# A change to a kernel

A Trainium2 kernel in raw Bass for eight cores. Each change is traced through the code before it is run; then its result is given, and at the end why.

## The inputs

From the reference program:

~~~python
kernel_name = 'mk_decoder_preln_d2_seqx_r8_25a1ff'
~~~

The reference program's inputs, by name, type and shape, before any split over the cores:

~~~text
x: float32 [16, 256, 128]
ctx_1024: float32 [16, 64, 128]
itok_BxSx64_0_2047: int32 [16, 256, 64]
mask_Bx1xSxS2_fk1: float32 [16, 1, 256, 64]
L0_attn_Wkv: float32 [128, 2048]
L0_attn_bkv: float32 [2048]
L0_attn_Wq: float32 [128, 1024]
L0_attn_bq: float32 [1024]
L0_attn_Wp: float32 [1024, 128]
L0_attn_bp: float32 [128]
L0_xattn_W_q: float32 [128, 128]
L0_xattn_W_kv_down: float32 [128, 128]
L0_xattn_W_kv_up: float32 [256, 128]
L0_xattn_W_out: float32 [128, 128]
L0_ffn_ln_scale: float32 [128]
L0_ffn_ln_bias: float32 [128]
L0_ffn_gate_w: float32 [8, 128]
L0_ffn_Wg: float32 [8, 128, 256]
L0_ffn_Wu: float32 [8, 128, 256]
L0_ffn_Wd: float32 [8, 256, 128]
L0_ffn_sWg: float32 [128, 256]
L0_ffn_sWu: float32 [128, 256]
L0_ffn_sWd: float32 [256, 128]
L1_attn_f_in_w: float32 [644, 128]
L1_attn_f_conv_w: float32 [384, 4]
L1_attn_f_conv_b: float32 [384]
L1_attn_f_dt_bias: float32 [4]
L1_attn_f_A_log: float32 [4]
L1_attn_f_Dp: float32 [4]
L1_attn_f_norm_w: float32 [256]
L1_attn_f_out_w: float32 [128, 256]
L1_attn_b_in_w: float32 [644, 128]
L1_attn_b_conv_w: float32 [384, 4]
L1_attn_b_conv_b: float32 [384]
L1_attn_b_dt_bias: float32 [4]
L1_attn_b_A_log: float32 [4]
L1_attn_b_Dp: float32 [4]
L1_attn_b_norm_w: float32 [256]
L1_attn_b_out_w: float32 [128, 256]
L1_xattn_W_q: float32 [128, 1024]
L1_xattn_W_k: float32 [128, 1024]
L1_xattn_W_v: float32 [128, 1024]
L1_xattn_W_o: float32 [1024, 128]
L1_ffn_gate_w: float32 [128, 8]
L1_ffn_gate_b: float32 [8]
L1_ffn_expert_w: float32 [8, 128, 128]
L1_ffn_expert_b: float32 [8, 128]
~~~

## The kernel

This version passes the check below. Parts that the changes do not touch are left out, as marked.

~~~python
from contextlib import ExitStack
import concourse.bass as bass
from concourse import mybir
F32 = mybir.dt.float32
F32R = mybir.dt.float32r
I32 = mybir.dt.int32
BF16 = mybir.dt.bfloat16
ALU = mybir.AluOpType
ACT = mybir.ActivationFunctionType
AX = mybir.AxisListType.X
LN_EXP = "natural_log_exp_and_others"
NCORES = 8
P = 128
BALL, S, D = 16, 256, 128
B = BALL // NCORES
U = S // P
# ... lines 17 to 20 left out
class Scope:
    def __init__(self, nc, stack, prefix, sems):
        self.nc, self.stack, self.prefix, self.sems = nc, stack, prefix, sems
    def sb(self, name, shape, dt=F32):
        return self.stack.enter_context(self.nc.sbuf_tensor(f"{self.prefix}_{name}", shape, dt))
    def ps(self, name, shape, dt=F32):
        return self.stack.enter_context(self.nc.psum_tensor(f"{self.prefix}_{name}", shape, dt))
    def sem(self, name):
        self.sems.append(self.nc.alloc_semaphore(f"{self.prefix}_{name}"))
        return self.sems[-1]
def bcast(ap, n, where):
    return ap.unsqueeze(where).to_broadcast(list(ap.shape[:where]) + [n] + list(ap.shape[where:]))
# ... lines 33 to 36 left out
def keep_busy(pe, out, operand, n):
    for _ in range(n):
        pe.matmul(out, operand, operand, start=True, stop=True)
class NormSems:
    def __init__(self, m):
        self.counted, self.inverted, self.eps_ready = m.sem("counted"), m.sem("inverted"), m.sem("eps_ready")
# ... lines 43 to 46 left out
class Norm:
# ... lines 48 to 57 left out
    def count(self, dve, x, t):
        dve.bn_stats(self.stats[:, t, :], x).then_inc(self.sems.counted, 1)
    def finish(self, dve):
        dve.wait_ge(self.sems.counted, self.base + self.n)
        for t in range(self.n):
            dve.bn_aggr(self.mv[:, t, :], self.stats[:, t, :]).then_inc(self.sems.counted, 1)
    def invert(self, act):
        if self.nth == 1:
            act.wait_ge(self.sems.eps_ready, 1)
        act.wait_ge(self.sems.counted, self.base + 2 * self.n)
        act.activation(self.ln[:, :], self.mv[:, :, 1], ACT.Ln, bias=self.sems.eps[:, 0:1]).then_inc(self.sems.inverted, 1)
        act.wait_ge(self.sems.inverted, 2 * self.nth - 1)
        act.activation(self.rstd[:, :], self.ln[:, :], ACT.Exp, scale=-0.5).then_inc(self.sems.inverted, 1)
# ... lines 71 to 74 left out
class Weights:
# ... lines 76 to 85 left out
    def wait(self, eng, group):
        eng.wait_ge(self.loaded[group], 16 * len(self.groups[group]))
# ... lines 88 to 103 left out
def row_counter(b, m, w, bias):
# ... lines 105 to 109 left out
    step, counted, logged = m.sem("index_step"), m.sem("rows_counted"), m.sem("logged")
    named = count[:, :, :, :].rearrange("p t g r -> p t (g r)")[:, :, 0:K]
    def count_rows(dve):
        w.wait(dve, "idx")
# ... lines 114 to 127 left out
        dve.scalar_tensor_tensor(idx[:, :], groups[:, :], -float(PACK), idx[:, :], ALU.mult, ALU.add).then_inc(step, 1)
        dve.wait_ge(step, 8)
        dve.tensor_scalar(wrap[:, :], idx[:, :], 1.0, float(2**BITS - 1), ALU.is_equal, ALU.mult).then_inc(step, 1)
        dve.tensor_scalar(idx[:, :], idx[:, :], 2.0, float(4**BITS - 1), ALU.is_equal, ALU.mult).then_inc(step, 1)
        dve.wait_ge(step, 10)
# ... lines 133 to 139 stand in the diff
        for g in range(BATCH):
            dve.scalar_tensor_tensor(hits[:, g, :, :].rearrange("p t k -> p (t k)"), groups[:, :], float(BATCH * n + g), unit[:, :],
                                     ALU.is_equal, ALU.mult).then_inc(step, 1)
    def sum_groups(dve, n):
        dve.wait_ge(step, 11 + (BATCH + 1) * n + BATCH)
        dve.tensor_reduce(packed[:, BATCH * n : BATCH * n + BATCH, :], hits[:, :, :, :], AX, ALU.add).then_inc(step, 1)
    def unpack(dve):
# ... lines 147 to 156 left out
        dve.tensor_scalar(log, named, 1.0, None, ALU.max).then_inc(counted, 1)
        dve.tensor_scalar(bias[:, :, :], named, 0.0, NEVER, ALU.is_equal, ALU.mult).then_inc(counted, 1)
    def take_logs(act):
        act.wait_ge(counted, 1)
        act.activation(log, log, ACT.Ln).then_inc(logged, 1)
    def finish_bias(dve):
        dve.wait_ge(logged, 1)
        dve.wait_ge(counted, 2)
        dve.tensor_tensor(bias[:, :, :], bias[:, :, :], log, ALU.add).then_inc(counted, 1)
        dve.wait_ge(counted, 3)
    return count_rows, find_groups, sum_groups, unpack, take_logs, finish_bias, counted
class ExpertHalves:
# ... lines 169 to 184 left out
    def scale_gate(self, dve):
        self.w.wait(dve, "ge")
        dve.tensor_copy(self.lnb_rows[:, :], bcast(self.w["ge_bias"][:, 0], P, 1)).then_inc(self.gate_prep, 1)
# ... lines 188 to 198 left out
    def turn(self, pe, ident, bank, u):
        pe.wait_ge(self.xn_ready, B * u + B)
        for b in range(B):
            mm = pe.transpose(bank[:, P * b : P * b + P], self.xn[:, B * u + b, :], ident[:, :])
        mm.then_inc(self.xn_turned, 1)
    def copy_turned(self, act, bank, u):
        some = slice(B * P * u, B * P * u + B * P)
        act.wait_ge(self.xn_turned, u + 1)
        act.activation(self.xT[:, 0, some], bank[:, 0 : B * P], ACT.Copy).then_inc(self.xT_high, 1)
        act.activation(self.xnT[:, some], bank[:, 0 : B * P], ACT.Copy).then_inc(self.xnT_ready, 1)
# ... lines 209 to 213 left out
    def copy_high(self, act, i):
        n, some = self.parts[i]
        act.activation(self.halves[n][:, 0, some, :], self.raw[n][:, some, :], ACT.Copy).then_inc(self.high, 1)
# ... lines 217 to 220 left out
class CrossContext:
    H, HD = 16, 64
    HP = H // 2
    SCALE = 1.0 / HD**0.5
    def __init__(self, keep, w):
        self.w = w
        self.keyed = keep.sb("keyed", [D, B, self.H, K])
        self.valued = keep.sb("valued", [P, B, self.HP, D])
        self.mask_halves = keep.sb("mask_halves", [P, 2, NT, K], F32R)
        self.ident = keep.sb("ident_rounded", [P, P], F32R)
    def begin(self, m, banks):
        self.blocks = {n: m.sb(f"{n}_blocks", [P, B, self.HP, 2, K]) for n in ("key", "value")}
# ... lines 233 to 236 left out
    def scale_mask(self, pool):
        self.w.wait(pool, "xa")
# ... lines 239 to 244 left out
        pool.tensor_copy(self.ident[:, :], self.w["ident"][:, :]).then_inc(self.mask_low, 1)
    def project(self, pe, which):
        if which == "value":
            pe.wait_ge(self.block_ready, 4)
        else:
            self.w.wait(pe, "xa")
        weight = self.w["xa_wk" if which == "key" else "xa_wv"]
        for c in range(self.HP):
# ... lines 253 to 267 left out
        bank = self.banks[j % 2]
# ... lines 269 to 279 left out
    def copy_folded(self, act, j):
        act.wait_ge(self.fold_mm, j + 1)
        bank = self.banks[j % 2]
        if j < 4:
            op = act.activation(self.keyed[:, :, 4 * j : 4 * j + 4, :].rearrange("p b (c e) k -> p c b (e k)", c=2),
                                bank[:, :].rearrange("p (c b k) -> p c b k", c=2, b=B), ACT.Copy, scale=self.SCALE)
        else:
            b, half = (j - 4) // 2, (j - 4) % 2
            op = act.activation(self.valued[:, b, 4 * half : 4 * half + 4, :], bank[:, :].rearrange("p (c d) -> p c d", d=D), ACT.Copy)
        op.then_inc(self.folded, 1)
class SelfBuffers:
    H, HD = 16, 64
    HP, Q = H // 2, B * H
    PP = P // BALL
    NALL = S // PP
    HT = NALL // U
    def __init__(self, nc, sems):
        H, HP, Q, HT, NALL = self.H, self.HP, self.Q, self.HT, self.NALL
        with ExitStack() as stack:
            m = Scope(nc, stack, "sa", sems)
            with ExitStack() as until_folded:
                folded = Scope(nc, until_folded, "sa", sems)
                self.wqT, self.wkT = folded.sb("wqT", [P, HP, D]), folded.sb("wkT", [P, HP, D])
            self.mh = m.sb("m_heads", [D, 4, 4, D])
            with ExitStack() as until_turned:
                self.xn = Scope(nc, until_turned, "sa", sems).sb("xn", [P, NT, D])
            self.yT = m.sb("yT", [D, U, B, P])
            self.qbias = m.sb("q_bias", [D, H])
            self.one = m.sb("one", [1, P])
            self.idle = m.sb("idle_operand", [P, P])
            self.ccol = m.sb("const_column", [D, 1])
# ... lines 311 to 315 left out
            self.xallT = m.sb("x_all_T", [D, NALL, P])
            self.shifted = m.sb("shifted", [P, 2 * HT, BALL])
            self.rowmax = m.sb("rowmax", [P, 2 * HT])
            self.rowsum = m.sb("rowsum", [P, 2 * HT])
            self.rinv = m.sb("rinv", [P, 2 * HT])
# ... lines 321 to 328 stand in the diff
    def __init__(self, keep):
        self.keys = keep.sb("keys", [P, B, self.H, K])
        self.vals = keep.sb("vals", [P, B, self.HP, self.VW])
        self.cT = keep.sb("cT", [P, B, 2, K])
        self.kT = keep.sb("kT", [P, B, K])
def attentions(nc, block, stack, x, ident, w, sems, own_norm, all_norm, ga_norms, next_norms, bias, sa, gathered, halves, cross):
    H, HD, HP, Q, PP, NALL, HT = sa.H, sa.HD, sa.HP, sa.Q, sa.PP, sa.NALL, sa.HT
    NCH = len(all_norm)
# ... lines 337 to 339 left out
    m = Scope(nc, stack, "sa", sems)
    xall, xallT, xnT, ah, mh, qk, yT = sa.xall, sa.xallT, sa.xnT, sa.ah, sa.mh, sa.qk, sa.yT
    wqT, wkT, one, idle, ccol, qbias = sa.wqT, sa.wkT, sa.one, sa.idle, sa.ccol, sa.qbias
    spread, probsT, shifted, probs = sa.spread, sa.probsT, sa.shifted, sa.probs
    rowmax, rowsum, rinv = sa.rowmax, sa.rowsum, sa.rinv
    oT = qk[:, :, :, :, :].rearrange("d s b h e -> d (s b h e)").rearrange("d (b h s) -> d b h s", b=B, h=H)
    count_rows, find_groups, sum_groups, unpack_counts, take_logs, finish_bias, counted = row_counter(sa.counter, m, w, bias)
    IN = HT // 2
    banks = m.ps("banks", [P, 8, 512])
    psum_bank = [banks[:, n, :] for n in range(8)]
    own_ready, own_turned, own_high, own_low = (m.sem(n) for n in ("own_ready", "own_turned", "own_high", "own_low"))
    a_mm, a_high, a_low, qbias_mm, qbias_ready = (m.sem(n) for n in ("a_mm", "a_high", "a_low", "qbias_mm", "qbias_ready"))
    ccol_mm, ccol_ready, q_mm, q_ready, m_mm, m_ready = (m.sem(n) for n in ("ccol_mm", "ccol_ready", "q_mm", "q_ready", "m_mm", "m_ready"))
    xn_ready, xn_pool, xn_turned, xallT_ready, zeroed = (m.sem(n) for n in ("xn_ready", "xn_pool", "xn_turned", "xallT_ready", "zeroed"))
# ... lines 354 to 360 stand in the diff
    o_banks = [[(0, 1, 2, 3), (6, 7, 4, 0)], [(2, 3, 4, 5), (6, 7, 0, 2)]]
    y_bank, turned_bank = [1, 3], [6, 1]
    Q_BANKS = ((4, 5, 0, 1), (0, 1, 2))
    M_BANKS = (3, 0, 1, 2)
    CCOL_BANK = CTX_BANK = 5
    VAL_BANK = 3
    def q_bank(u, n):
        return psum_bank[Q_BANKS[u][n % len(Q_BANKS[u])]]
    def m_bank(n):
        return psum_bank[M_BANKS[n]]
    def place(h):
        return 2 * (h // 2 // 4) + h % 2, h // 2 % 4
    heads = sorted(range(H), key=place)
    def o_view(u, half, k):
        at = P * u + PP * IN * half
        return oT[:, :, :, at : at + PP * IN].rearrange("d b h (i k e) -> d k (b h) i e", k=PP // 2, e=2)[:, k, :, :, :]
    def o_bank(u, half, k):
        return psum_bank[o_banks[u][half][k]].rearrange("d (i e q) -> d q i e", e=2, q=Q)
    OWN_TILES = 5
    def normalise(eng, n, tiles, ready):
        for g in tiles:
            tile = xall[:, CT * n + g, :]
            all_norm[n].tile(eng, tile, tile, g).then_inc(ready, 1)
    GH, GD, GP, VW = gathered.H, gathered.HD, gathered.HP, gathered.VW
# ... lines 385 to 399 left out
    ps_m, ps_o = psum_bank[2], psum_bank[6]
    ps_ctx = psum_bank[CTX_BANK][:, 0 : B * K].rearrange("p (b k) -> p b k", b=B)
    ps_k = psum_bank[CTX_BANK][:, 128 : 128 + B * K].rearrange("p (b k) -> p b k", b=B)
    ps_v = psum_bank[VAL_BANK][:, 0 : B * D].rearrange("p (b d) -> p b d", b=B)
    halves.begin(g)
    cross.begin(g, [psum_bank[3], psum_bank[7]])
    ctx_mm, ctx_ready, key_mm, key_ready = (g.sem(n) for n in ("ctx_mm", "ctx_ready", "key_mm", "key_ready"))
# ... lines 407 to 414 left out
    def _(sp):
        w.start(sp, "own")
        w.start(sp, "sa_bq")
        for n in range(2):
            half = slice(HP // 2 * n, HP // 2 * n + HP // 2)
# ... lines 420 to 423 left out
        for name in ("sa_vp", "idx", "ga"):
            w.start(sp, name)
        sp.wait_ge(attended, 2)
        for name in ("ge", "xa", "gd", "ss", "te"):
            w.start(sp, name)
    @block.gpsimd
    def _(pool):
# ... lines 431 to 451 stand in the diff
        for b in range(B):
            pool.tensor_tensor(keys[:, b, :, :], bcast(kT[:, b, :], GH, 1), bcast(hmask[:, :], K, 2), ALU.mult).then_inc(keys_ready, 1)
        cross.scale_mask(pool)
    @block.tensor
    def _(pe):
        pe.wait_ge(idle_ready, 1)
        keep_busy(pe, psum_bank[7][:, 0:P], idle[:, :], 14)
        w.wait(pe, "own")
        pe.wait_ge(own_ready, NT)
        for t in range(NT):
            mm = pe.transpose(psum_bank[5][:, P * t : P * t + P], sa.xn[:, t, :], ident[:, :])
        mm.then_inc(own_turned, 1)
        keep_busy(pe, psum_bank[7][:, 0:P], idle[:, :], 4)
        w.wait(pe, "sa_bq")
        bq = w["sa_bq"]
        def fold_queries(half):
            pe.wait_ge(qk_loaded[half], 32)
            for i in range(4):
                for n in (2 * half, 2 * half + 1):
# ... lines 471 to 473 left out
                    mm = pe.matmul(psum_bank[bank][:, P * at : P * at + P], wqT[r : r + HD, c, :], wkT[r : r + HD, c, :], start=True, stop=True)
            mm.then_inc(a_mm, 2)
        def query_bias(some):
            for c in some:
                mm = pe.matmul(psum_bank[6][:, 2 * c : 2 * c + 2], wkT[:, c, :], bq[:, c, :], start=True, stop=True)
# ... lines 479 to 481 left out
        def turn(j):
# ... lines 483 to 486 left out
            if j >= 2:
                pe.wait_ge(xallT_ready, j - 1)
            else:
                pe.wait_ge(qbias_ready, 1)
            for i in range(4):
                mm = pe.transpose(psum_bank[x_bank[j % 2]][:, P * i : P * i + P], xall[:, 4 * j + i, :], ident[:, :])
            mm.then_inc(xn_turned, 1)
        def queries(u, some):
            for n in some:
                at_bank, at = place(heads[n])
                back = len(Q_BANKS[u])
                pe.wait_ge(a_low, at_bank + 1 if u == 0 else 4)
                if u == 0 and n in (2, 3):
                    pe.wait_ge(a_low, n - 1)
                elif n >= back:
                    pe.wait_ge(q_ready, H * u + n - back + 1)
                elif u:
                    pe.wait_ge(q_ready, H)
                product(pe, q_bank(u, n)[:, 0 : B * P], lambda half: ah[:, half, at_bank, at, :],
                        lambda half: xnT[:, half, B * P * u : B * P * u + B * P]).then_inc(q_mm, 1)
        wvT, wp, bv, bp = w["sa_wvT"], w["sa_wp"], w["sa_bv"], w["sa_bp"]
        def fold_values(pair):
            w.wait(pe, "sa_vp")
            pe.wait_ge(a_low, 4)
            pe.wait_ge(q_ready, U * H)
            for i in range(4):
                for n in (2 * pair, 2 * pair + 1):
                    h = heads[4 * n + i]
                    r, c = HD * (h % 2), h // 2
                    at_bank, at = place(h)
# ... lines 517 to 525 stand in the diff
                    for e in range(2):
                        s2, i_all = PP // 2 * (HT * u + i) + k, HT * u + i
                        mm = pe.matmul(psum_bank[s_bank[u]][Q * k : Q * k + Q, BALL * (2 * i + e) : BALL * (2 * i + e) + BALL],
                                       qk[:, s2, :, :, e].rearrange("d b h -> d (b h)"),
                                       xallT[:, i_all, BALL * (2 * k + e) : BALL * (2 * k + e) + BALL],
                                       start=True, stop=True, skip_group_check=True)
            return mm
        pe.wait_ge(own_low, 1)
        for n in range(4):
# ... lines 535 to 545 stand in the diff
        pe.wait_ge(q_ready, H)
        pe.wait_ge(xallT_ready, 4)
        queries(1, [3, 4])
        scores(0, [0, 1, 2])
        queries(1, [5, 6])
        scores(0, [3, 4])
        queries(1, [7, 8])
        scores(0, [5, 6])
        turn(4)
        turn(5)
        queries(1, [9, 10])
        scores(0, [7, 8, 9])
        queries(1, [11, 12])
        scores(0, [10, 11])
        queries(1, [13, 14])
# ... lines 561 to 572 stand in the diff
                if i == 0 and half == 0:
                    pe.wait_ge(probsT_ready, u + 1)
                    if u:
                        pe.wait_ge(o_copied, 7)
                        pe.wait_ge(key_ready, 1)
                        pe.wait_ge(val_ready, 1)
                    else:
                        pe.wait_ge(m_ready, 4)
                if i == 0 and half == 1:
                    pe.wait_ge(o_copied, 8 * u + 1)
                for k in range(4):
                    rows, i_u = slice(2 * BALL * k, 2 * BALL * k + 2 * BALL), IN * half + i
                    mm = pe.matmul(psum_bank[o_banks[u][half][k]][:, 2 * Q * i : 2 * Q * i + 2 * Q], xall[rows, HT * u + i_u, :],
                                   probsT[rows, u, i_u, :], start=True, stop=True)
            if i == IN - 1:
                mm.then_inc(attended, 1)
        def project(u, some):
            pe.wait_ge(o_copied, 2 * 4 * (u + 1))
            y = psum_bank[y_bank[u]][:, 0 : B * P]
            for n in some:
                at_bank, at = place(heads[n])
                mm = pe.matmul(y, mh[:, at_bank, at, :], oT[:, :, heads[n], P * u : P * u + P], start=(n == 0), stop=(n == H - 1))
            if n == H - 1:
                mm.then_inc(projected, 1)
        def turn_y(u):
            pe.wait_ge(y_copied, u + 1)
            for b in range(B):
                mm = pe.transpose(psum_bank[turned_bank[u]][:, D * b : D * b + D], yT[:, u, b, :], ident[:, :])
            mm.then_inc(y_turned, 1)
        def latent():
            w.wait(pe, "ga")
            pe.wait_ge(soft, 8)
            pe.matmul(ps_ctx, w["ga_downT"][:, :], w["ctxT"][:, :], start=True, stop=True).then_inc(ctx_mm, 1)
        def keys_values():
            pe.wait_ge(ctx_ready, 2)
            pe.matmul(ps_k, w["ga_upT"][:, 0:D], cT[:, :, 0, :], start=True, stop=True).then_inc(key_mm, 1)
            for b in range(B):
                mm = pe.matmul(ps_v[:, b, :], cT[:, b, :, :].rearrange("p e k -> p (e k)"), w["ga_upT"][:, D : 2 * D], start=True, stop=True)
            mm.then_inc(val_mm, 1)
        def turn_x(u):
            pe.wait_ge(gxn_ready, B * u + B)
            for b in range(B):
                mm = pe.transpose(ps_m[:, 256 + P * b : 256 + P * b + P], gxn[:, B * u + b, :], ident[:, :])
# ... lines 616 to 621 left out
        def gather_scores(n):
# ... lines 623 to 625 left out
            else:
                pe.wait_ge(o_copied, 4 * 4)
# ... lines 628 to 634 left out
        def turn_probs(n, half):
# ... lines 636 to 641 left out
            for c in range(4 * half, 4 * half + 4):
                mm = pe.transpose(ps_p[:, c, :], gprobs[:, n % 2, P * c : P * c + P], ident[:, :])
# ... lines 644 to 654 left out
        def turn_o(u):
# ... lines 656 to 658 left out
            for b in range(B):
                mm = pe.transpose(ps_m[:, P * b : P * b + P], go[:, b, :], ident[:, :])
            mm.then_inc(o_turned, 1)
        def gather_project(u):
            pe.wait_ge(oT_ready, u + 1)
            for b in range(B):
# ... lines 665 to 676 stand in the diff
                attend(1, 0, range(2 * n - 8, 2 * n - 6))
            if 8 <= n < 12:
                attend(1, 1, range(2 * n - 16, 2 * n - 14))
        for n in range(H):
            project(1, [n])
# ... lines 682 to 721 left out
        halves.turn(pe, ident, psum_bank[4], 0)
# ... lines 723 to 726 left out
        keep_busy(pe, ps_o[:, 0:P], ident[:, :], 10)
        halves.turn(pe, ident, psum_bank[5], 1)
        keep_busy(pe, ps_o[:, 0:P], ident[:, :], 6)
    @block.scalar
    def _(act):
        act.preload_act_table_set(LN_EXP)
        own_norm.invert(act)
        act.wait_ge(own_turned, 1)
        act.activation(xnT[:, 0, :], psum_bank[5], ACT.Copy).then_inc(own_high, 1)
        def copy_a(n):
            act.wait_ge(a_mm, n // 2 * 2 + 2)
# ... lines 738 to 744 stand in the diff
        def copy_queries(u, some):
            for n in some:
                h = heads[n]
                act.wait_ge(q_mm, H * u + n + 1)
                act.activation(qk[:, S // 4 * u : S // 4 * u + S // 4, :, h, :].rearrange("d s b e -> d b s e"),
                               q_bank(u, n)[:, 0 : B * P].rearrange("d (b s e) -> d b s e", b=B, e=2),
                               ACT.Identity, bias=qbias[:, h : h + 1]).then_inc(q_ready, 1)
        def copy_turned(j):
            act.wait_ge(xn_turned, j + 1)
            act.activation(xallT[:, 4 * j : 4 * j + 4, :], psum_bank[x_bank[j % 2]].rearrange("p (i t) -> p i t", t=P),
                           ACT.Copy).then_inc(xallT_ready, 1)
# ... lines 756 to 784 stand in the diff
            act.wait_ge(attended, 2 * u + half + 1)
            for k in some:
                act.activation(o_view(u, half, k), o_bank(u, half, k), ACT.Copy).then_inc(o_copied, 1)
        def copy_y(u):
            act.wait_ge(projected, u + 1)
            act.activation(yT[:, u, :, :], psum_bank[y_bank[u]][:, 0 : B * P].rearrange("d (b s) -> d b s", b=B),
# ... lines 791 to 798 stand in the diff
                act.activation(cT[:, :, e, :], ps_ctx, ACT.Copy).then_inc(ctx_ready, 1)
        def copy_keys():
            act.wait_ge(key_mm, 1)
            act.activation(kT[:, :, :], ps_k, ACT.Copy).then_inc(key_ready, 1)
        def copy_x(u):
            act.wait_ge(gxn_turned, u + 1)
            act.activation(gxnT[:, B * P * u : B * P * u + B * P], ps_m[:, 256:512], ACT.Copy).then_inc(gxnT_ready, 1)
        def copy_gather_queries(u):
            act.wait_ge(gq_mm, u + 1)
            act.activation(qT[:, u, :], ps_m[:, 0 : B * P], ACT.Copy, scale=GSCALE).then_inc(qT_ready, 1)
# ... lines 809 to 813 left out
        def copy_probs(n, half):
            if n >= 2:
                act.wait_ge(gattended, n - 1)
            act.wait_ge(probs_turned, 2 * n + half + 1)
            act.activation(gprobsT[:, n % 2, 4 * half : 4 * half + 4, :], ps_p[:, 4 * half : 4 * half + 4, :], ACT.Copy).then_inc(gprobsT_ready, 1)
        def copy_gathered(u):
            act.wait_ge(o_turned, u + 1)
            act.activation(goT[:, :, :], ps_m[:, 0:256].rearrange("p (b q) -> p b q", b=B), ACT.Copy).then_inc(oT_ready, 1)
# ... lines 822 to 832 stand in the diff
            halves.copy_high(act, i)
        copy_o(1, 1)
        act.wait_ge(ccol_ready, 1)
        copy_y(0)
        ga_norms[0].invert(act)
# ... lines 838 to 843 left out
        ga_norms[1].invert(act)
# ... lines 845 to 866 left out
        next_norms[0].invert(act)
        cross.copy_folded(act, 4)
        cross.copy_folded(act, 5)
        halves.copy_turned(act, psum_bank[4], 0)
# ... lines 871 to 873 left out
        next_norms[1].invert(act)
        halves.copy_turned(act, psum_bank[5], 1)
    @block.vector
    def _(dve):
        w.wait(dve, "own")
# ... lines 879 to 882 left out
        for t in range(NT):
            own_norm.tile(dve, sa.xn[:, t, :], x[:, t, :], t).then_inc(own_ready, 1)
        def statistics(n):
            dve.wait_ge(all_loaded[n], 16)
            for i in range(CT):
                all_norm[n].count(dve, xall[:, CT * n + i, :], i)
            all_norm[n].finish(dve)
        def apply(n):
            all_norm[n].ready(dve)
            normalise(dve, n, range(OWN_TILES), xn_ready)
        def split_a(n):
            dve.wait_ge(a_high, n + 1)
            dve.tensor_tensor(ah[:, 1, n, :, :], psum_bank[n].rearrange("p (c d) -> p c d", d=D), ah[:, 0, n, :, :],
                              ALU.subtract).then_inc(a_low, 1)
        dve.wait_ge(own_high, 1)
        dve.tensor_tensor(xnT[:, 1, :], psum_bank[5], xnT[:, 0, :], ALU.subtract).then_inc(own_low, 1)
# ... lines 899 to 910 left out
        def softmax(u):
            dve.wait_ge(scored, u + 1)
            logits = psum_bank[s_bank[u]].rearrange("p (g t) -> p g t", t=BALL)
            if u:
                dve.wait_ge(soft, 6 * u)
            dve.tensor_reduce(rowmax[:, :], logits, AX, ALU.max).then_inc(soft, 1)
            dve.wait_ge(soft, 6 * u + 1)
            dve.tensor_tensor(shifted[:, :, :], logits, bcast(rowmax[:, :], BALL, 2), ALU.subtract).then_inc(soft, 1)
            dve.wait_ge(exp_ready, u + 1)
            dve.tensor_reduce(rowsum[:, :], probs[:, :, :], AX, ALU.add).then_inc(soft, 1)
# ... lines 921 to 927 stand in the diff
                pick = lambda ap: ap.rearrange("p (i e) t -> p i e t", e=2)[:, :, e, :]
                dve.tensor_tensor(spread[:, :, e, e, :], pick(probs[:, :, :]),
                                  pick(bcast(rinv[:, :], BALL, 2)), ALU.mult).then_inc(soft, 1)
            dve.wait_ge(soft, 6 * u + 6)
            dve.transpose(probsT[:, u, :, :].rearrange("p i (e q) -> p i e q", e=2),
                          spread[:, :, :, :, :].rearrange("p i e f t -> p i e (f t)")).then_inc(probsT_ready, 1)
        def add(u):
            dve.wait_ge(y_turned, u + 1)
            some = slice(B * u, B * u + B)
            dve.tensor_tensor(x[:, some, :], x[:, some, :], psum_bank[turned_bank[u]][:, 0 : B * D].rearrange("p (b d) -> p b d", b=B),
# ... lines 938 to 946 left out
        def take_values():
# ... lines 948 to 950 left out
            dve.tensor_tensor(dst, src, bcast(bcast(pmask[:, :], GD, 2), B * GP, 1), ALU.mult).then_inc(val_ready, 1)
        def shift(n):
# ... lines 953 to 957 left out
            dve.tensor_tensor(glogits[:, :, :], ps_s, bcast(bias[:, n, :], GH, 1), ALU.add).then_inc(logits_ready, 1)
# ... lines 959 to 961 left out
            dve.tensor_tensor(gshifted[:, n % 2, :, :], glogits[:, :, :], bcast(gmax[:, n % 2, :], K, 2),
                              ALU.subtract).then_inc(shifted_ready, 1)
        def divide(n):
# ... lines 965 to 970 left out
            dve.tensor_tensor(go[:, n % B, :].rearrange("p (c e d) -> p c e d", c=GP, e=2), out[:, :, :, 0:GD],
                              bcast(grinv[:, n % 2, :, :], GD, 3), ALU.mult).then_inc(o_ready, 1)
# ... lines 973 to 976 left out
            dve.wait_ge(gx_out, u + 1)
            for b in range(B):
                next_norms[u].count(dve, x[:, B * u + b, :], b)
            next_norms[u].finish(dve)
# ... lines 981 to 989 stand in the diff
        halves.scale_gate(dve)
        for i in range(3):
            halves.subtract(dve, i)
        add(0)
# ... lines 994 to 1013 left out
def gated_experts(nc, block, stack, x, ident, w, sems, norms, next_norms, halves, rows, done):
# ... lines 1015 to 1040 left out
    def _(pe):
# ... lines 1042 to 1050 left out
        def down(e):
            if e == 0:
                w.wait(pe, "gd")
# ... lines 1054 to 1077 left out
        keep_busy(pe, ps_l[:, 0:P], ident[:, :], 14)
        for u in range(U):
            rows.turn(pe, ident, ps_u[0][u], range(B * u, B * u + B))
            keep_busy(pe, ps_l[:, 0:P], ident[:, :], 2)
    @block.scalar
    def _(act):
# ... lines 1084 to 1096 left out
        for u in range(U):
            next_norms[u].invert(act)
# ... lines 1099 to 1101 left out
    def _(dve):
# ... lines 1103 to 1109 left out
        dve.tensor_tensor(g(0), ps_l[:, 0 : NT * E].rearrange("p (t e) -> p t e", e=E), bcast(gs[:, 3, :], E, 2), ALU.mult).then_inc(gated, 1)
        dve.wait_ge(gated, 4)
        dve.tensor_tensor(g(1), g(0), bcast(gbias[:, :], NT, 1), ALU.add).then_inc(gated, 1)
# ... lines 1113 to 1115 left out
        dve.tensor_tensor(g(2), g(1), bcast(gs[:, 4, :], E, 2), ALU.subtract).then_inc(gated, 1)
# ... lines 1117 to 1121 left out
        dve.tensor_tensor(g(4), g(3), bcast(gs[:, 6, :], E, 2), ALU.mult).then_inc(gated, 1)
        dve.wait_ge(gated, 10)
        def choose(n, step):
# ... lines 1125 to 1128 left out
            dve.tensor_tensor(even, left, bcast(top, E, 2), ALU.is_equal).then_inc(gated, 1)
            dve.wait_ge(gated, step + 2)
            dve.tensor_tensor(mark, even, bcast(order[:, :], NT, 1), ALU.mult).then_inc(gated, 1)
# ... lines 1132 to 1134 left out
            dve.tensor_tensor(pick, mark, bcast(first, E, 2), ALU.is_equal).then_inc(gated, 1)
# ... lines 1136 to 1139 left out
        def weigh():
# ... lines 1141 to 1150 left out
            dve.tensor_tensor(weight[:, :, :], g(13), bcast(gs[:, 11, :], E, 2), ALU.mult).then_inc(gated, 1)
# ... lines 1152 to 1194 left out
def put_mask(pe, cross, banks, n):
    for half in range(2):
        for part in range(2):
            pe.matmul(banks[half], cross.ident[:, :], bcast(cross.mask_halves[:, part, n, :], 8, 1), start=(part == 0), stop=False)
def state_space(nc, block, stack, x, ident, w, sems, next_norms, rows, cross, ps_scores):
# ... lines 1200 to 1214 left out
    sc = m.sb("scores", [P, DIRS, NT, P])
# ... lines 1216 to 1269 left out
    def _(pool):
        for d in range(DIRS):
            pool.memset(pad[:, d, :, :, hole(d) : hole(d) + TAPS - 1], 0.0).then_inc(padded, 1)
        w.wait(pool, "ss")
        pool.wait_ge(prep, 9)
        def mask_decays(v, q):
# ... lines 1276 to 1278 left out
            pool.tensor_tensor(an[:, q, :, :], bcast(inclusive(d)[:, :], HEADS, 1), bcast(a[:, d, g, :], P, 2), ALU.mult).then_inc(masked_ready, 1)
        def skip(v, q):
# ... lines 1281 to 1285 left out
            pool.tensor_tensor(xd[:, q, :, :], view, bcast(w["ss_dp"][:, d, :], HEADDIM, 2), ALU.mult).then_inc(xd_ready, 1)
# ... lines 1287 to 1295 left out
    def _(pe):
        w.wait(pe, "ss")
# ... lines 1298 to 1319 left out
        def turn_features(d, g):
# ... lines 1321 to 1323 left out
            for c in range(CH):
                mm = pe.transpose(ps_turned[d][g % 2][:, P * c : P * c + P], xs[:, d, c, g // U, P * (g % U) : P * (g % U) + P], ident[:, :])
# ... lines 1326 to 1369 left out
        def turn(v, q):
# ... lines 1371 to 1374 left out
            for c in range(2):
                mm = pe.transpose(ps_t[q][:, P * c : P * c + P], y3[:, q, P * c : P * c + P], ident[:, :])
# ... lines 1377 to 1426 left out
        rows.turn(pe, ident, turned_rows[0], [B * q for q in range(U)])
# ... lines 1428 to 1432 left out
        rows.turn(pe, ident, turned_rows[1], [B * q + 1 for q in range(U)])
        keep_busy(pe, ps_t[0][:, 384:512], ident[:, :], 4)
    @block.scalar
    def _(act):
        w.wait(act, "ss")
# ... lines 1438 to 1444 left out
        def copy_projections(d):
            for c in range(CH):
                act.wait_ge(in_mm, CH * d + c + 1)
                act.activation(pad[:, d, c, :, first(d) : first(d) + S], ps_in[c][:, :].rearrange("p (b s) -> p b s", b=B), ACT.Copy).then_inc(in_ready, 1)
# ... lines 1449 to 1456 left out
        def copy_c(d):
            act.wait_ge(c_mm, d + 1)
            act.activation(cs[:, d, :], ps_c[:, :], ACT.Copy).then_inc(c_ready, 1)
        def copy_turned(d, g):
            act.wait_ge(turned_in, NT * d + g + 1)
            act.activation(xb[:, d, g, :], ps_turned[d][g % 2][:, 0 : INNER + STATE], ACT.Copy).then_inc(xb_ready, 1)
# ... lines 1463 to 1468 left out
        copy_turned(0, 0)
        copy_turned(0, 1)
        features(1, 1)
        copy_turned(0, 2)
        copy_turned(0, 3)
# ... lines 1474 to 1484 left out
        def copy_state(v):
# ... lines 1486 to 1488 left out
            act.activation(st[:, :], ps_s[0:STATE, 0:INNER], ACT.Copy).then_inc(state_ready, 1)
# ... lines 1490 to 1493 left out
        def copy_gated(v, q):
# ... lines 1495 to 1498 left out
            act.activation(yT[:, q, :, :], ps_t[q][:, 0:INNER].rearrange("p (c j) -> p c j", c=2), ACT.Copy).then_inc(yT_ready, 1)
# ... lines 1500 to 1504 left out
        def invert_rows(b):
            next_norms[b].invert(act)
        def copy_rows(b):
            rows.copy(act, turned_rows[b], rows.xnT[:, :].rearrange("d (u b q) -> d b u q", b=B, u=U)[:, b, :, :])
        def copy_out(v, q):
            d, g = tile(v, q)
            act.wait_ge(out_mm, 2 * v + q + 1)
            act.activation(y_out[:, d, g, :], ps_t[q][:, INNER : INNER + D], ACT.Copy).then_inc(out_ready, 1)
        decays(0, 0)
        copy_c(1)
        copy_turned(1, 0)
        copy_turned(1, 1)
        decays(0, 1)
        for v in range(NV - 1):
            copy_state(v)
            if v == 0:
                copy_turned(1, 2)
                copy_turned(1, 3)
# ... lines 1523 to 1550 left out
    def _(dve):
        w.wait(dve, "ss")
# ... lines 1553 to 1562 left out
        def mask_scores(d):
            dve.wait_ge(g_mm, d + 1)
            dve.tensor_tensor(sc[:, d, :, :], ps_c[:, :].rearrange("p (g i) -> p g i", g=NT), bcast(inclusive(d)[:, :], NT, 1), ALU.mult).then_inc(g_ready, 1)
# ... lines 1566 to 1569 left out
        over_tiles = lambda ap: bcast(ap, NT, 2)
# ... lines 1571 to 1577 left out
        for d in range(DIRS):
            op = dve.tensor_tensor(ow[:, d, :, :], w[f"{dirs[d]}_out_w"][:, :, :], bcast(w[f"{dirs[d]}_norm_w"][:, :], D, 2), ALU.mult)
# ... lines 1580 to 1588 left out
        def times_dt(v, q):
# ... lines 1590 to 1595 left out
            dve.tensor_tensor(ux[:, q, :, :], view, bcast(dt[:, d, g, :], HEADDIM, 2), ALU.mult).then_inc(u_ready, 1)
        def inputs(v, q):
            d, g = tile(v, q)
            n = 2 * v + q
            if q == 0:
# ... lines 1601 to 1604 left out
                dve.tensor_tensor(ud[:, :, :], ux[:, 0, :, :], bcast(eb[:, 0, :], HEADDIM, 2), ALU.mult).then_inc(ud_ready, 1)
            dve.wait_ge(ex_ready, n + 1)
            dve.tensor_tensor(mt[:, q, :, :], ex[:, q, :, :], bcast(sc[:, d, g, :], HEADS, 1), ALU.mult).then_inc(mt_ready, 1)
        flat = lambda ap: ap.rearrange("p h d -> p (h d)")
        def carried(v):
# ... lines 1610 to 1612 left out
            dve.tensor_tensor(yi[:, :, :], ps_s[:, INNER : 2 * INNER].rearrange("p (h d) -> p h d", h=HEADS),
                              bcast(eb[:, 1, :], HEADDIM, 2), ALU.mult).then_inc(inter_ready, 1)
# ... lines 1615 to 1687 left out
class Rows:
# ... lines 1689 to 1698 left out
    def turn(self, pe, ident, bank, tiles):
        self.n_ready += len(tiles)
        pe.wait_ge(self.ready, self.n_ready)
        for i, t in enumerate(tiles):
            mm = pe.transpose(bank[:, P * i : P * i + P], self.xn[:, t, :], ident[:, :])
        mm.then_inc(self.turned, 1)
    def copy(self, act, bank, columns):
        self.n_turned += 1
        act.wait_ge(self.turned, self.n_turned)
        act.activation(columns, bank[:, 0 : B * P].rearrange("p (i q) -> p i q", q=P), ACT.Copy).then_inc(self.xnT_ready, 1)
class ThresholdExperts:
# ... lines 1710 to 1712 left out
    def __init__(self, m, x, ident, w, norms, small, large):
        E = self.E
        self.x, self.ident, self.w, self.norms = x, ident, w, norms
# ... lines 1716 to 1725 left out
        self.both = m.sb("te_both", [P, NT, D])
# ... lines 1727 to 1742 left out
    def turn(self, pe, g):
        pe.wait_ge(self.xn_ready, self.G * g + self.G)
        for i, t in enumerate(self.tiles(g)):
            mm = pe.transpose(self.ps_t[g][:, P * i : P * i + P], self.xn[:, t, :], self.ident[:, :])
        mm.then_inc(self.xn_turned, 1)
    def gate_logits(self, pe, g):
        self.w.wait(pe, "te")
# ... lines 1750 to 1759 left out
    def turn_weights(self, pe, g):
        pe.wait_ge(self.gated, self.STEPS * (g + 1))
        for i, t in enumerate(self.tiles(g)):
            mm = pe.transpose(self.ps_l[g][0 : self.E, P + P * i : 2 * P + P * i], self.weight[:, t, :], self.ident[:, :])
# ... lines 1764 to 1769 left out
    def invert(self, act, g):
        self.norms[g].invert(act)
    def copy_turned(self, act, g):
        act.wait_ge(self.xn_turned, g + 1)
        act.activation(self.xnT[:, self.some(g), :], self.ps_t[g][:, 0 : self.G * P].rearrange("p (t q) -> p t q", q=P), ACT.Copy).then_inc(self.xnT_ready, 1)
# ... lines 1775 to 1777 left out
    def copy_weights(self, act, g):
        act.wait_ge(self.turned, g + 1)
        act.activation(self.wT[:, self.some(g), :], self.ps_l[g][0 : self.E, P : P + self.G * P].rearrange("p (t q) -> p t q", q=P), ACT.Copy).then_inc(self.wT_ready, 1)
    def copy_biases(self, act, g):
        act.wait_ge(self.bias_mm, g + 1)
        act.activation(self.bias[:, self.some(g), :], self.ps_t[g][:, 256 : 256 + self.G * D].rearrange("p (t d) -> p t d", d=D), ACT.Copy).then_inc(self.bias_ready, 1)
# ... lines 1784 to 1795 left out
    def gate(self, dve, g, k):
# ... lines 1797 to 1799 left out
        if k == 0:
            dve.wait_ge(self.logits_mm, g + 1)
            logits = self.ps_l[g][:, 0 : self.G * E].rearrange("p (g e) -> p g e", e=E)
            op = dve.tensor_tensor(gt(0), logits, bcast(self.w["te_gb"][:, :], self.G, 1), ALU.add)
# ... lines 1804 to 1807 left out
        elif k == 2:
            op = dve.tensor_tensor(gt(1), gt(0), bcast(gs(0), E, 2), ALU.subtract)
# ... lines 1810 to 1814 left out
        elif k == 5:
            op = dve.tensor_tensor(gt(3), gt(2), bcast(gs(2), E, 2), ALU.mult)
# ... lines 1817 to 1854 left out
def cross_attention(nc, block, stack, x, ident, w, sems, next_norms, cross, rows, ps_scores, out_dram, stored):
    H, HP = cross.H, cross.HP
# ... lines 1857 to 1890 left out
    def _(pe):
        def scores(n):
            for half in range(2):
                mm = first_scores(pe, cross, rows, ps_s, n, half)
            mm.then_inc(scored, 1)
# ... lines 1896 to 1903 left out
        def attend(n, half):
            if n >= 2 and half == 0:
                pe.wait_ge(x_out, n - 1)
            pe.wait_ge(probsT_ready, 2 * n + half + 1)
            for c in range(4 * half, 4 * half + 4):
                mm = pe.matmul(ps_y[n % 2][:, 0:D], probsT[:, n % 2, c, :], cross.valued[:, TILE_ORDER[n] % B, c, :], start=(c == 0), stop=(c == HP - 1))
            if half:
                mm.then_inc(attended, 1)
# ... lines 1912 to 1944 left out
    def _(act):
# ... lines 1946 to 1950 left out
        def copy_probs(n):
            if n >= 2:
                act.wait_ge(attended, n - 1)
            for half in range(2):
                act.wait_ge(probs_turned, 2 * n + half + 1)
                act.activation(probsT[:, n % 2, 4 * half : 4 * half + 4, :], ps_a[half], ACT.Copy).then_inc(probsT_ready, 1)
# ... lines 1957 to 1974 left out
    def _(dve):
        def shift(n):
# ... lines 1977 to 1983 left out
            dve.tensor_tensor(shifted[:, i, :, :], ps_s[i][:, :, :], bcast(rowmax[:, i, :], K, 2), ALU.subtract).then_inc(shifted_ready, 1)
        def invert(n):
            i = n % 2
            dve.wait_ge(exp_ready, n + 1)
            if n >= 2:
                dve.wait_ge(rinv_ready, n - 1)
                dve.wait_ge(normed_ready, n - 1)
            dve.tensor_reduce(rowsum[:, i, :], probs[:, i, :, :], AX, ALU.add).then_inc(summed, 1)
            dve.wait_ge(summed, n + 1)
            dve.reciprocal(rinv[:, i, :], rowsum[:, i, :]).then_inc(rinv_ready, 1)
# ... lines 1994 to 2013 left out
        w.wait(dve, "te")
# ... lines 2015 to 2050 left out
def decoder(nc, dram, out_dram):
    sems = []
    with ExitStack() as stack:
        m = Scope(nc, stack, "g", sems)
        w = Weights(m, dram, GROUPS)
        x, ident = w["x"], w["ident"]
# ... lines 2057 to 2059 left out
        all_norm = [Norm(m, f"all{n}", S * BALL // P // 4, norm_sems) for n in range(4)]
# ... lines 2061 to 2067 left out
        def run(stage, *args):
            with ExitStack() as own, nc.Block() as block:
                stage(nc, block, own, x, ident, w, stage_sems, *args)
# ... lines 2071 to 2076 left out
        sa = SelfBuffers(nc, sems)
# ... lines 2078 to 2106 left out
    tiles = lambda v: c(v.reshape((B, U, P) + v.shape[2:]).transpose(2, 1, 0, 3).reshape(P, NT, v.shape[2]))
# ... lines 2108 to 2159 left out
~~~

## The check

Each version is built for the chip and then run in the instruction-level simulator with its race detector on. The run must end, and the outputs must be finite and agree with the reference within bounds. A version can fail by a data race, a semaphore race, a deadlock, NaN or inf, wrong values, a read of memory that it has not written, or a refusal by the build. The simulator fills memory that was never written with NaN and refuses most reads of bytes that still belong to an earlier tile.

## Change 1, to the kernel above

~~~diff
--- before.py
+++ after.py
@@ -133,7 +133,6 @@
         dve.scalar_tensor_tensor(unit[:, :], wrap[:, :], 1.0, idx[:, :], ALU.add, ALU.add).then_inc(step, 1)
         dve.wait_ge(step, 11)
         find_groups(dve, 0)
-        sum_groups(dve, 0)
     def find_groups(dve, n):
         if n:
             dve.wait_ge(step, 11 + BATCH + 1)
@@ -321,8 +320,6 @@
             self.probsT = m.sb("probsT", [P, U, HT, 2 * Q])
             self.xall = m.sb("x_all", [P, NALL, D])
             self.qk = m.sb("queries", [D, S // 2, B, H, 2])
-            self.vsum = m.sb("value_bias_terms", [P, HP, D])
-            self.ones = m.sb("ones", [P, 1])
 class GatheredKeys:
     H, HD = 16, 8
     HP, VW = H // 2, 2 * (HD + 1)
@@ -354,7 +351,6 @@
     scored, soft, exp_ready, probsT_ready = (m.sem(n) for n in ("scored", "soft", "exp_ready", "probsT_ready"))
     attended, o_copied, projected, x_out = (m.sem(n) for n in ("attended", "o_copied", "projected", "x_out"))
     idle_ready, y_copied, y_turned = m.sem("idle_ready"), m.sem("y_copied"), m.sem("y_turned")
-    vsum_ready = m.sem("value_bias_terms_ready")
     qk_loaded = [m.sem(f"qk_loaded{n}") for n in range(2)]
     all_loaded = [m.sem(f"x_all_loaded{n}") for n in range(NCH)]
     s_bank, x_bank = [4, 5], [6, 7]
@@ -431,21 +427,13 @@
         pool.memset(idle[:, :], 0.0).then_inc(idle_ready, 1)
         own_norm.sems.set_eps(pool)
         pool.memset(one[:, :], 1.0).then_inc(zeroed, 1)
-        pool.memset(sa.ones[:, :], 1.0).then_inc(zeroed, 1)
         pool.memset(spread[:, :, :, :, :], 0.0).then_inc(zeroed, 1)
         for n in range(NCH):
             all_norm[n].ready(pool)
             normalise(pool, n, range(OWN_TILES, CT), xn_pool)
-        w.wait(pool, "sa_vp")
-        vsum, wp, bv = sa.vsum, w["sa_wp"], w["sa_bv"]
-        pool.tensor_tensor(vsum[:, :, :], wp[:, :, :], bcast(bv[:, :], D, 2), ALU.mult).then_inc(vsum_ready, 1)
-        for n, c in ((1, 4), (2, 2), (3, 1)):
-            pool.wait_ge(vsum_ready, n)
-            pool.tensor_tensor(vsum[:, 0:c, :], vsum[:, 0:c, :], vsum[:, c : 2 * c, :], ALU.add).then_inc(vsum_ready, 1)
-        pool.wait_ge(vsum_ready, 4)
-        pool.tensor_tensor(vsum[0:1, 0, :], vsum[0:1, 0, :], w["sa_bp"][:, :], ALU.add).then_inc(vsum_ready, 1)
         w.wait(pool, "ga")
         pool.wait_ge(key_ready, 1)
+        pool.wait_ge(counted, 2)
         for h2 in range(2):
             col = vals[:, :, :, h2 * (GD + 1) + GD].rearrange("p b c -> p (b c)")
             pool.tensor_copy(col, bcast(pmask[:, h2], B * GP, 1)).then_inc(ones_ready, 1)
@@ -517,9 +505,11 @@
                     mm = pe.matmul(m_bank(n)[:, P * at : P * at + P], wvT[r : r + HD, c, :], wp[r : r + HD, c, :], start=True, stop=True)
             mm.then_inc(m_mm, 2)
         def fold_bias():
-            pe.wait_ge(vsum_ready, 5)
-            pe.wait_ge(soft, 8)
-            pe.matmul(psum_bank[CCOL_BANK][:, 384:385], sa.vsum[:, 0, :], sa.ones[:, :], start=True, stop=True).then_inc(ccol_mm, 1)
+            pe.wait_ge(key_ready, 1)
+            column = psum_bank[CCOL_BANK][:, 384:385]
+            for c in range(HP):
+                pe.matmul(column, wp[:, c, :], bv[:, c : c + 1], start=(c == 0), stop=False)
+            pe.matmul(column, bp[:, :], one[0:1, 0:1], start=False, stop=True).then_inc(ccol_mm, 1)
         def scores(u, some):
             for i in some:
                 for k in range(4):
@@ -535,11 +525,11 @@
             queries(0, [n])
             mm = query_bias(range(2 * n, 2 * n + 2))
         mm.then_inc(qbias_mm, 1)
-        keep_busy(pe, psum_bank[7][:, 0:P], idle[:, :], 6)
-        queries(0, range(4, 8))
+        keep_busy(pe, psum_bank[7][:, 0:P], idle[:, :], 3)
+        queries(0, range(4, 10))
         turn(0)
         turn(1)
-        queries(0, range(8, H))
+        queries(0, range(10, H))
         turn(2)
         turn(3)
         queries(1, range(3))
@@ -561,12 +551,15 @@
         scores(0, [12, 13])
         queries(1, [15])
         scores(0, [14, 15]).then_inc(scored, 1)
+        pe.wait_ge(q_ready, U * H)
+        pe.wait_ge(xallT_ready, 6)
         turn(6)
         turn(7)
+        scores(1, range(4))
         fold_values(0)
+        scores(1, range(4, 8))
+        fold_values(1)
         pe.wait_ge(xallT_ready, NTURN)
-        scores(1, range(8))
-        fold_values(1)
         scores(1, range(8, HT)).then_inc(scored, 1)
         def attend(u, half, some):
             for i in some:
@@ -665,12 +658,11 @@
                 mm = pe.matmul(ps_m[:, 256 + P * b : 256 + P * b + P], goT[:, b, :], w["ga_outT"][:, :], start=True, stop=True)
             mm.then_inc(gprojected, 1)
         attend(0, 0, range(IN))
+        latent()
+        attend(0, 1, range(5))
+        keys_values()
+        attend(0, 1, range(5, IN))
         fold_bias()
-        latent()
-        attend(0, 1, range(IN))
-        keys_values()
-        pe.wait_ge(o_copied, 2)
-        keep_busy(pe, psum_bank[y_bank[0]][:, 0:P], ident[:, :], 3)
         for n in range(H):
             project(0, [n])
             if 4 <= n < 8:
@@ -738,7 +730,6 @@
             act.activation(ah[:, 0, n, :, :], psum_bank[n].rearrange("p (c d) -> p c d", d=D), ACT.Copy).then_inc(a_high, 1)
         for n in range(4):
             copy_a(n)
-        all_norm[0].invert(act)
         act.wait_ge(qbias_mm, 1)
         act.activation(qbias[:, :], psum_bank[6][:, 0:H], ACT.Copy).then_inc(qbias_ready, 1)
         act.wait_ge(qbias_ready, 1)
@@ -756,29 +747,29 @@
         def soften(u):
             act.wait_ge(soft, 6 * u + 2)
             act.activation(probs[:, :, :], shifted[:, :, :], ACT.Exp, scale=SCALE).then_inc(exp_ready, 1)
-        copy_queries(0, range(6))
-        all_norm[1].invert(act)
-        copy_queries(0, range(6, 8))
+        copy_queries(0, range(1))
+        all_norm[0].invert(act)
+        copy_queries(0, range(1, 10))
         copy_turned(0)
         copy_turned(1)
-        copy_queries(0, range(8, 10))
+        all_norm[1].invert(act)
+        copy_queries(0, range(10, 14))
         all_norm[2].invert(act)
-        copy_queries(0, range(10, 15))
-        all_norm[3].invert(act)
-        copy_queries(0, range(15, H))
+        copy_queries(0, range(14, H))
         copy_turned(2)
         copy_turned(3)
-        copy_queries(1, range(3))
-        copy_queries(1, range(3, 9))
+        copy_queries(1, range(1))
+        all_norm[3].invert(act)
+        copy_queries(1, range(1, 9))
         copy_turned(4)
         copy_turned(5)
         copy_queries(1, range(9, H))
-        copy_turned(6)
-        copy_turned(7)
         def copy_values(n):
             act.wait_ge(m_mm, n // 2 * 2 + 2)
             act.activation(mh[:, n, :, :], m_bank(n).rearrange("p (c d) -> p c d", d=D), ACT.Copy).then_inc(m_ready, 1)
         soften(0)
+        copy_turned(6)
+        copy_turned(7)
         for n in range(4):
             copy_values(n)
         def copy_o(u, half, some=range(4)):
@@ -791,8 +782,6 @@
                            ACT.Identity, bias=ccol[:, 0:1]).then_inc(y_copied, 1)
         def copy_latent():
             act.wait_ge(ctx_mm, 1)
-            act.wait_ge(ccol_mm, 1)
-            act.activation(ccol[:, :], psum_bank[CCOL_BANK][:, 384:385], ACT.Copy).then_inc(ccol_ready, 1)
             act.wait_ge(exp_ready, U)
             act.wait_ge(soft, 6 * U)
             for e in range(2):
@@ -822,11 +811,12 @@
         soften(1)
         copy_o(0, 0)
         copy_latent()
-        copy_o(0, 1, range(2))
         copy_keys()
-        copy_o(0, 1, range(2, 4))
+        copy_o(0, 1)
+        act.wait_ge(ccol_mm, 1)
+        act.activation(ccol[:, :], psum_bank[CCOL_BANK][:, 384:385], ACT.Copy).then_inc(ccol_ready, 1)
+        copy_o(1, 0)
         take_logs(act)
-        copy_o(1, 0)
         act.wait_ge(counted, 3)
         w.wait(act, "ge")
         for i in range(3):
@@ -921,7 +911,7 @@
             dve.wait_ge(soft, 6 * u + 3)
             dve.reciprocal(rinv[:, :], rowsum[:, :]).then_inc(soft, 1)
             dve.wait_ge(soft, 6 * u + 4)
-            dve.wait_ge(zeroed, 3)
+            dve.wait_ge(zeroed, 2)
             if u:
                 dve.wait_ge(probsT_ready, u)
             for e in range(2):
@@ -981,9 +971,10 @@
         count_rows(dve)
         softmax(0)
         softmax(1)
-        find_groups(dve, 1)
+        sum_groups(dve, 0)
         w.wait(dve, "ga")
         take_values()
+        find_groups(dve, 1)
         sum_groups(dve, 1)
         unpack_counts(dve)
         finish_bias(dve)
~~~

### Trace

**Step 1. Hunks, in order.**
- count_rows: `sum_groups(dve, 0)` is dropped. It reads hits, writes packed and increments step.
- SelfBuffers: `vsum` and `ones` are removed.
- `vsum_ready` is removed.
- Pool: one memset and the vsum chain go, so `zeroed` ends at 2. `counted >= 2` is added before the writes to `vals` and `keys`.
- fold_bias: nine matmuls into bank 5, column 384, after `key_ready >= 1`.
- PE: keep_busy drops to 3, and turn(0) and turn(1) follow query 9.
- PE: new waits `q_ready >= 32` and `xallT_ready >= 6`. scores(1), fold_values and turns 6 and 7 are interleaved anew.
- PE: the order becomes latent, attend(0,1) first part, keys_values, the rest, fold_bias. The o_copied wait and keep_busy are removed.
- ACT: the inverts of all_norm, the query copies, copy_turned(6) and copy_turned(7) move.
- ACT: the ccol read leaves copy_latent and now follows copy_o(0,1). take_logs follows copy_o(1,0).
- DVE: `zeroed` threshold is 2. The order is sum_groups(0), take_values, find_groups(1).

**Step 2. The step counter.** Is a count lost? sum_groups(0) waits for `11 + BATCH` and adds one. find_groups(1) then waits for `11 + BATCH + 1`, and sum_groups(1) for `11 + 2*BATCH + 1`. The call order is still find 0, sum 0, find 1, sum 1, so every threshold is met.

**Step 3. `zeroed`.** The memsets of `one` and `spread` give 2, and softmax waits for 2, so it needs both. PE reads `one` in fold_bias after `probsT_ready >= 1`, which DVE raises after that wait. The read of `one` is therefore ordered. Other waits on `zeroed`, if any, lie in omitted lines.

**Step 4. Operands of fold_bias.** `bv[:, c : c + 1]` is [P,1] and `wp[:, c, :]` is [P,D]. The output is 128 partitions by 1 column. `bp` has one row and meets `one[0:1, 0:1]`, so K=1. start is set on c=0 only, and the last matmul has stop. `sa_vp` was waited for in fold_values. The start clears bank 5's bits, but ctx was read before `ctx_ready` 2 and ps_k before `key_ready` 1. No open group is broken.

**Step 5. Early queries and inverts.** HT is 16, NALL is 32 and IN is 8. Queries 4 to 9 wait for q_ready 1 to 6. ACT supplies 1, then invert(0), then the rest. invert(0) now comes after qbias_mm and q_mm 1, which need a_low up to 2 through query 3. If DVE ran apply(0) before split_a(1) this would be a cycle. That DVE order is in the omitted lines 899 to 910, so no finding is based on it. invert(1) follows copy_turned(1), but turns 0 and 1 cover tiles 0 to 7, which are norm 0 alone. Turns 2 and 3 need norm 1, inverted before. Norms 2 and 3 likewise precede turns 4 to 7. The order of the inverts stays 0, 1, 2, 3, so the shared thresholds hold.

**Step 6. Scores of u=1.** scores(1, range(4)) reads xallT tiles 16 to 19, and range(4, 8) reads tiles 20 to 23. Those are turns 4 and 5, so `xallT_ready >= 6` covers them. The last eight tiles wait for NTURN. They write bank 5, whose last query was copied before q_ready 16. fold_values(0) writes banks 3 and 0, fold_values(1) banks 1 and 2, all after `q_ready` 32. turn(6) waits for xallT 5 and turn(7) for 6. ACT copies 6 and 7 after soften(0), which depends on scored 1. These close.

**Step 7. Wait cycles in the tail.** PE: attend(0,0), latent (soft 8), attend(0,1) first five (o_copied 1), keys_values (ctx_ready 2), the rest, fold_bias (key_ready 1). ACT: soften(1), copy_o(0,0), copy_latent, copy_keys, copy_o(0,1), ccol read, copy_o(1,0), take_logs. Each ACT wait on PE is fed by a PE instruction already reachable. Pool's `counted >= 2` comes from DVE's unpack, which needs take_values. The waits of take_values stand in omitted lines; the printed part shows no dependence on Pool. No cycle is visible.

**Step 8. Banks of attend(0,1).** They are 6, 7, 4 and 0. Bank 0 is freed by o_copied 1. Banks 6 and 7 were read before NTURN. Bank 4 was read by softmax(0) before probsT_ready 1. latent's bank 5 is free once soft is 8. These are ordered.

**Step 9. Who reads bank 5 last, and who overwrites it?** `CCOL_BANK = CTX_BANK = 5`, and `o_banks[1][0]` is (2,3,4,5), so attend(1,0) with k=3 writes bank 5. With Q=32 each i covers 64 columns. i=0 writes columns 0 to 63, i=3 writes 192 to 255, i=6 writes 384 to 447 and i=7 writes 448 to 511. Column 384, the ccol value, is overwritten at i=6, issued at n=7 of the projection loop.

**Step 10. Does a wait order the ccol read before it?** The waits in attend(1,0) at i=0 are `probsT_ready >= 2`, `o_copied >= 7`, `key_ready >= 1` and `val_ready >= 1`. project(0) adds `o_copied >= 8`. On ACT, key_ready and all of o_copied 1 to 8 are raised by instructions ahead of `act.activation(ccol[:, :], psum_bank[CCOL_BANK][:, 384:385], ...)`. That read raises only `ccol_ready`, whose one visible waiter is ACT itself before copy_y(0). probsT_ready and val_ready come from DVE and do not follow the ccol read. In the passing version the read stood in copy_latent, ahead of ctx_ready and key_ready, so key_ready covered it. The move takes that cover away.

**Step 11. Could another edge close it?** ccol_mm orders only the matmul before the read, not the read before the next write. The four projections before attend(1,0) and the matmuls to i=6 give distance in time but no semaphore edge. attend and the loop are printed whole. From i=0 PE may write bank 5 on all partitions while ACT reads it, and PSUM page rules in the Trainium skill make two engines in one bank and quadrant a collision even at other columns. At i=6 the very bytes are shared.

**Step 12. Remaining place.** take_values now runs before find_groups(1). Whether `vals` shares bytes with the counter's buffers depends on omitted lines, so no finding is made.

**Step 13. Weighing.** The removed buffers and the counters close. The unseen DVE order around split_a is only a possibility. The unordered ACT read of bank 5 against attend(1,0) follows from printed lines and exists on every schedule as a missing edge, though the two may be far apart in time. The forecast is a data race on PSUM bank 5. The remaining doubt is that the read normally finishes well before the write.

Verdict before the run: it fails with a data race (chance of passing: 27 in 100).

### Result

The version failed with a data race.

~~~text
PsumBankConflict: PSUM bank conflict (core 0): PE WRITE(sa_banks) and the earlier PE WRITE(sa_banks) both use PSUM bank 5, partitions 0-31, and nothing orders them: the earlier instruction is PE instruction #526 and engine PE is only synchronized with PE instructions through #517. PSUM collision: two Tensor Engine matmuls from different row tiles (stationary operands at SBUF partitions 0 and 96, tiling mode 32x128) write the same PSUM bank quadrant (partitions 0-127 and 0-127) without ordering. The PE array runs different row tiles of one tiling mode concurrently; on trn2 this is NRT error 1004 (PSUM_COLLISION) at 4 or more fp32 columns per matmul and silently wrong sums at 1-2 columns.
Prior Instruction I-781 :  PE Matmult out=[dt.float32@sa_banks_set+2944:[[4096, 128], [1, 1]]] in=[dt.float32@sa_one_set:[[128, 1], [1, 1]], dt.float32@g_w_sa_bp_set:[[128, 1], [1, 128]]] start_tensor_calc=False stop_tensor_calc=True tile_size=(32, 128) tile_position=(0, 0)  update:S[sa_ccol_mm]++1
Current Instruction I-799 :  PE Matmult out=[dt.float32@sa_banks_set+2560:[[4096, 128], [1, 64]]] in=[dt.float32@sa_probsT_set+197632:[[2048, 32], [1, 64]], dt.float32@sa_x_all_set+395264:[[4096, 32], [1, 128]]] start_tensor_calc=True stop_tensor_calc=True tile_size=(32, 128) tile_position=(96, 0) 
~~~

## Trying a fix

The message names two PE writes of bank 5. The earlier, with `sa_one` and `sa_bp`, is the K=1 matmul ending `fold_bias` on row tile 0; its offset 2944 is 5*512+384. The current one, offset 2560, is k=3, i=0 of `attend(1, 0, ...)` on row tile 96. PE is synchronised with itself only through #517, short of #526, since `key_ready`, `val_ready` and `o_copied` are reached without `ccol_mm`. The change set this off by putting `fold_bias()` after `keys_values()`, ending it in a 32-row matmul, and moving the ACT read behind `copy_o(0, 1)`. A repair needs a PE wait before that attend. `ccol_ready` covers the matmul and also step 10's read; `ccol_mm` alone would leave the read open. The other printed bank reuses in attend have their copies awaited.

~~~diff
--- before.py
+++ after.py
@@ -568,4 +568,5 @@
                     if u:
                         pe.wait_ge(o_copied, 7)
+                        pe.wait_ge(ccol_ready, 1)
                         pe.wait_ge(key_ready, 1)
                         pe.wait_ge(val_ready, 1)
~~~

The ACT read waits for `ccol_mm`, so `ccol_ready` puts both that matmul and the read before any bank 5 write of `attend(1, 0, ...)`. No cycle arises: the read needs `attended` 2 and `ccol_mm`, both issued earlier on PE, and `copy_o(1, 0)` stands after it. No count or space changes. What remains is a fault hidden by this one, most likely in the left-out lines around `take_values` or the counter buffers; that risk is moderate. Chance of passing: 83 in 100.

The patched version passed the check.

The patched version's pass confirms that the PE pair is ordered and that no other fault shows; it was not run on a chip. The wait cures the fault and gives up only the overlap of `attend(1, 0, ...)` with the ccol read, since `project(0, [0])` already waits for `o_copied` 8. No part of the change is undone. The forecast's remark on `take_values` and the counter buffers was a guess at left-out lines.

## Why change 1 failed

The rule comes from the Trainium skill's TensorE and PSUM pages: different row tiles must not write one PSUM bank at once, and software has to keep them apart. A chip is exposed if they overlap: status 1004 or wrong data. Whether this pair overlaps in time was not run. Before the change fold_bias was one K=128 matmul, and the ccol read stood ahead of `ctx_ready` and `key_ready`, so the wait for `key_ready` covered both.

The trace in hindsight. The forecast was right. Steps 9 and 10 decided it. The trace followed only the ACT read; the reported pair is on PE and lacks the same edge. Step 11 asked of `ccol_mm` only what it orders for ACT and did not test PE against PE, although step 4 had noted K=1.

Recounted, 64 columns per i puts column 384 at i=6, issued at n=7, as stated. For this pair the shared bank quadrant is enough, whatever the columns, so i=0 already meets it. One detail in step 11 is false: `project(0, [n])` runs before `attend` in each pass, so five projections (n = 0 to 4) precede attend(1,0), not four. The finding does not depend on it. Steps 5, 7 and 12 leaned on left-out lines; the pass of the patched version settles their doubts for the simulator.

To carry over. When a matmul with a small K is moved or added, list the PE writes before and after it to the same bank and partition quadrant from another row tile of the same tiling mode. For each pair, find on PE, ahead of the later write, an explicit drain or a wait that follows the completion of the earlier one.
